# A change to a kernel

A Trainium2 kernel in raw Bass. Each change is traced through the code before it is run; then its result is given, and at the end why.

## The inputs

From the reference program:

~~~python
kernel_name = 'mk_gnn_resnorm_d1_gnn_r8_82d4e1'
~~~

The reference program's inputs, by name, type and shape:

~~~text
x: float32 [12500, 128]
src: int32 [200000]
dst: int32 [200000]
edge_attr_42: float32 [200000, 42]
edge_weight: float32 [200000]
node_vec: float32 [12500]
L0_gnn_w_rel1: float32 [10, 128, 128]
L0_gnn_root1: float32 [128, 128]
L0_gnn_b1: float32 [128]
L0_gnn_w_rel2: float32 [10, 128, 128]
L0_gnn_root2: float32 [128, 128]
L0_gnn_b2: float32 [128]
~~~

## The kernel

This version passes the check below. Parts that the changes do not touch are left out, as marked.

~~~python
import concourse.bass as bass
from concourse import mybir
from contextlib import ExitStack
F32 = mybir.dt.float32
BF16 = mybir.dt.bfloat16
I32 = mybir.dt.int32
U32 = mybir.dt.uint32
ALU = mybir.AluOpType
ACT = mybir.ActivationFunctionType
AX = mybir.AxisListType
N = 12500
E = 200000
C = 128
R = 10
MSG = 42
TYPE0 = 16
P = 128
GT = 8
# ... lines 19 to 29 left out
NBLOCK = -(-N // P)
# ... lines 31 to 38 left out
LASTE = E - (NGROUP - 1) * GE
LASTP = LASTE // GT
TE = U * GE
XR = 4
# ... lines 43 to 45 left out
def general_path(nc, ctx, branch_sems, x, src, dst, edge_attr, w_rel1, root1, b1, w_rel2, root2, b2, out, table1, table2,
# ... lines 47 to 49 left out
    with mem:
        def sb(name, shape, dt=F32):
            return mem.enter_context(nc.sbuf_tensor("g_" + name, shape, dt))
        def sem(name):
            shared = next(free, None)
            return ctx.enter_context(nc.semaphore("g_" + name)) if shared is None else shared
        ident = sb("ident", [P, P])
# ... lines 57 to 90 left out
        x_in = sb("x_in", [P, XR, C])
        h_s = sb("h_s", [P, 2, P])
        y_out = sb("y_out", [P, 2, RC])
        rows = sb("rows", [P, U, GT, C])
        wall = [rows[:, 0:2, :, :].rearrange("p s j c -> p (s j) c")[:, 0:R, :], sb("wall1", [P, R, C])]
        idx_s = sb("idx_s", [P, U, GT], U32)
        hit = sb("hit", [P, U, GT, W], BF16)
        hit_typ = sb("hit_typ", [P, U, GT, R], BF16)
# ... lines 99 to 107 left out
        S = room[:, 0:2 * GT * W].rearrange("p (q j w) -> p q j w", q=2, j=GT)
# ... lines 109 to 114 left out
        ps_agg = mem.enter_context(nc.psum_tensor("g_ps_agg", [P, 512], F32))
        ps_cnt = mem.enter_context(nc.psum_tensor("g_ps_cnt", [P, 512], F32))
        ps_y = [mem.enter_context(nc.psum_tensor(f"g_ps_y{k}", [P, 512], F32)) for k in range(3)]
# ... lines 118 to 129 left out
        attr_used = sem("attr_used")
# ... lines 131 to 139 left out
        x_loaded = [sem(f"x_loaded{r}") for r in range(XR)]
        xt_ready = sem("xt_ready")
        xt_done = sem("xt_done")
        y_ready = sem("y_ready")
        y_taken = sem("y_taken")
# ... lines 145 to 148 left out
        idx_ready = sem("idx_ready")
# ... lines 150 to 154 left out
        hit_ready = sem("hit_ready")
        cnt_ready = sem("cnt_ready")
        cnt_done = sem("cnt_done")
        S_ready = sem("S_ready")
        agg_ready = sem("agg_ready")
        agg_done = sem("agg_done")
        own = sem("own")
        held = sem("held")
# ... lines 163 to 185 left out
        def load_attr(eng, i, last=False, done=None):
# ... lines 187 to 276 left out
            def load_x(b, r):
                n = LASTN if isinstance(b, int) and b == NBLOCK - 1 else P
                sp.dma_start(x_in[0:n, r, :], x[bass.ds(b * P, n), :]).then_inc(x_loaded[r], 16)
# ... lines 280 to 365 left out
            def take_xt(b, q, n, used):
                act.wait_ge(xt_ready, b + 1)
                if used is not None:
                    act.wait_ge(root_ready, used)
                a_.copy(h_s[:, q, 0:n], ps_xt[q][:, 0:n]).then_inc(xt_done, 1)
# ... lines 371 to 407 left out
            def next_indices(l, i, s):
                act.wait_ge(agg_ready, i * U + (l * NGROUP + s + 1))
                if l == 0 and s == 0:
                    act.wait_ge(typed, i + 2)
                give_indices(i * U + (U + s), s)
            def relu(u, last=False):
                n = P + LASTN if last else 2 * P
                a_.activation(h_s[:, :, :].rearrange("p q n -> p (q n)")[:, 0:n], acc[:, bass.ds(u * (2 * P), n)],
                              ACT.Relu).then_inc(relu_done, 1)
# ... lines 417 to 445 left out
            def root_of_variance(u):
                act.wait_ge(fin_z, u + 2)
                a_.activation(std[:, :], mv[:, :, 1], ACT.Sqrt, bias=eps[:, 0:1]).then_inc(fin_std, 1)
# ... lines 449 to 474 left out
            def turn_x(w, r, n=P, first=False):
                w, r = w + r // XR, r % XR
                q = r % 2
                pe.wait_ge(x_loaded[r], w * 16 + 16)
                if not first:
                    pe.wait_ge(xt_done, w * XR + (r - 1))
                t_.transpose(ps_xt[q][:, 0:n], x_in[0:n, r, :], ident[0:n, 0:n]).then_inc(xt_ready, 1)
# ... lines 482 to 513 left out
            def count(slot):
                for j in range(GT):
                    last = t_.matmul(counts, lhsT=hit_typ[:, slot, j, :], rhs=hit[:, slot, j, :],
                                     start=(j == 0), stop=(j == GT - 1))
                return last
# ... lines 519 to 619 left out
        def general_dve(dve):
            v_ = nc.vector
            steps = [0]
            def link(ins):
                steps[0] += 1
                ins.then_inc(own, 1)
                dve.wait_ge(own, steps[0])
# ... lines 627 to 665 left out
            G_ = NGROUP
# ... lines 667 to 691 left out
            def bc1(ap, n, w):
                return ap.rearrange("p (u w) -> p u w", u=1).to_broadcast([P, n, w])
# ... lines 694 to 752 left out
            def add_counts(g):
                win = count_window(row_count, g)
                dve.wait_ge(cnt_ready, g + 1)
                dve.wait_ge(cnt_done, g + 1)
                v_.tensor_tensor(win, counts, win, ALU.add).then_inc(cnt_done, 1)
# ... lines 758 to 763 left out
            def make_S(i, s):
                return v_.tensor_tensor(S[:, s % 2, :, :], hit[:, s, :, :], bc(tiles(c_t, i * U + s), GT, W),
                                        ALU.mult)
            def add_sums(l, i, s):
                g = i * U + s
                base = dve.value_load(row_base[0:1, bass.ds(g, 1)], min_val=0, max_val=N - 1)
                dve.wait_ge(agg_ready, g + (l * NGROUP + 1))
                dve.wait_ge(agg_done, g + (l * NGROUP + 1))
                win = acc[:, bass.ds(base, W)]
                v_.tensor_tensor(win, sums, win, ALU.add).then_inc(agg_done, 1)
# ... lines 774 to 917 left out
PER = 7
LAPS = NBLOCK // PER
OCTS = 2 * NBLOCK
QUADS = 2 * OCTS
TPAD = 8 * OCTS
# ... lines 923 to 930 stand in the diff
HALFT = E - FULLT * P
NATF = (CHUNKS - 1) * P
OFFMAX = QWIN - TWIN
TOPMAX = RN - QWIN - 3 * P
# ... lines 935 to 939 left out
def gnn_kernel(nc, x, src, dst, edge_attr, w_rel1, root1, b1, w_rel2, root2, b2, out, table1, table2,
               type_row, row_scratch):
    ctx = ExitStack()
    with ctx:
        def sb(name, shape, dt=F32):
            return ctx.enter_context(nc.sbuf_tensor(name, shape, dt))
        def ps(name):
            return ctx.enter_context(nc.psum_tensor(name, [P, 512], F32))
        def sem(name):
            return ctx.enter_context(nc.semaphore(name))
# ... lines 950 to 955 left out
        turned = sem("turned")
# ... lines 957 to 963 left out
        held = sem("held")
# ... lines 965 to 967 left out
        attr_used = sem("attr_used")
        typ_step = sem("typ_step")
        typ_ready = sem("typ_ready")
        typ_turned = sem("typ_turned")
        typ_taken = sem("typ_taken")
# ... lines 973 to 981 stand in the diff
        fold_read = sem("fold_read")
        fold_done = sem("fold_done")
        x_loaded = [sem(f"x_loaded{k}") for k in range(PER)]
        xt_ready = sem("xt_ready")
        xt_taken = sem("xt_taken")
        rc_turned = sem("rc_turned")
        rc_step = sem("rc_step")
        rc_done = sem("rc_done")
        y_ready = sem("y_ready")
        y_taken = sem("y_taken")
# ... lines 992 to 998 left out
        fin_std = sem("fin_std")
# ... lines 1000 to 1007 stand in the diff
            nc, ctx, branch_sems, x, src, dst, edge_attr, w_rel1, root1, b1, w_rel2, root2, b2, out, table1, table2,
            type_row, row_scratch)
        ident = sb("ident", [P, P])
        iota_c = sb("iota_c", [P, TCOL])
# ... lines 1012 to 1016 left out
# ... lines 1017 to 1024 stand in the diff
        nat_d = sb("nat_d", [P, CHUNKS, P])
        nat_r = sb("nat_r", [P, CHUNKS, P])
        idx_t = sb("idx_t", [P, TPAD], U32)
# ... lines 1028 to 1036 stand in the diff
        flag_i = sb("flag_i", [1, 1], I32)
        sorted_p = sb("sorted_p", [P, 1])
# ... lines 1039 to 1041 left out
        typ_p = sb("typ_p", [P, 2 * GT])
# ... lines 1043 to 1055 stand in the diff
        x_in = sb("x_in", [P, PER, C])
        xt_s = sb("xt_s", [P, P])
        prod = sb("prod", [P, R + 4, C])
        z_s = sb("z_s", [P, C])
        h_s = sb("h_s", [P, C])
        o_s = sb("o_s", [P, C])
        stats = sb("stats", [P, 6])
        mv = sb("mv", [P, 2])
# ... lines 1064 to 1073 stand in the diff
        def laps(eng, singly=1):
            for start, end in [(0, 1), (1, LAPS - singly), *((n, n + 1) for n in range(LAPS - singly, LAPS))]:
                if end - start == 1:
                    yield start, start == 0, end == LAPS
# ... lines 1078 to 1088 left out
        def bc1(ap, n, w):
            return ap.rearrange("p (u w) -> p u w", u=1).to_broadcast([P, n, w])
# ... lines 1091 to 1137 left out
        def _(sp):
# ... lines 1139 to 1157 left out
            def load_x(l, b, k):
                n = block_rows(b)
                ap = (x, htab)[l]
                sp.dma_start(x_in[0:n, k, :], ap[bass.ds(b * P, n), :]).then_inc(x_loaded[k], 16)
# ... lines 1162 to 1169 left out
            for k in range(PER):
                load_x(0, k, k)
            sp.wait_ge(flags_done, 1)
            fast = sp.value_load(flag_i[0:1, 0:1], min_val=0, max_val=1)
            with sp.If(fast < 1):
# ... lines 1175 to 1180 stand in the diff
                    sp.dma_start(htab[bass.ds(b * P, n), :], h_s[0:n, :]).then_inc(h_saved, 16)
                for i, first, last in laps(sp, singly=2):
                    for k in range(PER):
                        s = i * PER + k
                        if not last:
                            sp.wait_ge(attr_used, s + 1)
# ... lines 1187 to 1198 stand in the diff
                for k in range(PER):
                    load_x(1, k, k)
                def load_resid(b):
                    n = block_rows(b)
                    sp.wait_ge(red_done, b + NBLOCK)
                    sp.dma_start(prod[0:n, R + 2, :], x[bass.ds(b * P, n), :]).then_inc(resid_in, 16)
                def save_out(b):
                    n = block_rows(b)
                    sp.wait_ge(fin_out, b + 1)
                    sp.dma_start(out[bass.ds(b * P, n), :], o_s[0:n, :]).then_inc(out_saved, 16)
# ... lines 1209 to 1221 stand in the diff
                sp.wait_ge(out_saved, 16 * NBLOCK)
        @blk.scalar
        def _(act):
            a_ = nc.scalar
# ... lines 1226 to 1247 left out
            with act.If(fast > 0):
                def give_indices(col, slot):
                    a_.copy(idx_s[:, slot, :], idx_t[:, bass.ds(col * GT, GT)]).then_inc(idx_ready, 1)
                def next_indices(l, i, o, last):
                    g = i * (2 * PER) + o
                    if last and o >= PER:
                        if l == 0:
                            act.wait_ge(agg_ready, g * 2 + 2)
                            give_indices(o - PER, o % PER)
                    else:
                        act.wait_ge(agg_ready, g * 2 + (l * QUADS + 2))
# ... lines 1259 to 1269 stand in the diff
                        act.wait_ge(h_saved, b * 16)
                    a_.activation(h_s[:, :], z_s[:, :], ACT.Relu).then_inc(relu_done, 1)
                def root_of_variance(b):
                    act.wait_ge(fin_z, b + 1)
                    a_.activation(std[:, :], mv[:, 1:2], ACT.Sqrt, bias=eps[:, 0:1]).then_inc(fin_std, 1)
                def take_block(l, b, at):
                    bb = b + l * NBLOCK
                    act.wait_ge(rc_done, bb + 1)
                    if not (l == 0 and isinstance(b, int) and b == 0):
                        act.wait_ge(red_done, bb)
                    for q in range(3):
                        act.wait_ge(y_ready, bb * 3 + (q + 1))
                        for c in range(min(4, R - 4 * q)):
                            r = 4 * q + c
# ... lines 1284 to 1318 stand in the diff
            pe.wait_ge(consts_done, NCONST)
            for n, nat in enumerate((nat_s, nat_r)):
                pe.wait_ge(nat_ready, n + 1)
                for q, bank in enumerate(tp_bank):
                    if n:
                        pe.wait_ge(turn_taken, q + 1)
                    for c in range(min(4, CHUNKS - 4 * q)):
                        ins = t_.transpose(bank[:, c * P:(c + 1) * P], nat[:, 4 * q + c, :], ident[:, :])
# ... lines 1327 to 1335 left out
            with pe.If(fast > 0):
                def turn_types(s):
                    pe.wait_ge(typ_ready, s + 1)
                    for h in range(2):
                        ins = t_.matmul(ps_misc[:, h * GT:(h + 1) * GT], lhsT=typ_a[:, h, :], rhs=pick[:, :],
                                        start=True, stop=True)
                    ins.then_inc(typ_turned, 1)
                def offsets(g):
                    _, off = nc.values_load_multi_w_load_instructions(
# ... lines 1345 to 1438 stand in the diff
            steps = [0]
            def link(ins):
                steps[0] += 1
                ins.then_inc(own, 1)
                dve.wait_ge(own, steps[0])
            v_.memset(nat_s[:, CHUNKS - 1, :].bitcast(I32), 0).then_inc(pad_set, 1)
# ... lines 1445 to 1451 left out
            for q, bank in enumerate(tp_bank):
                n = min(4 * P, TPAD - 4 * P * q)
                dve.wait_ge(turned, q + 1)
                ins = v_.tensor_copy(idx_t[:, 4 * P * q:4 * P * q + n], bank[:, 0:n])
                ins.then_inc(turn_taken, 1)
            dve.wait_ge(turn_taken, 4)
            dve.sem_inc(idx_done, 1)
            dve.wait_ge(dst_in, 48)
# ... lines 1460 to 1470 stand in the diff
                dve.wait_ge(turned, 4 + q + 1)
                v_.tensor_copy(rel_t[:, 4 * P * q:4 * P * q + n], bank[:, 0:n]).then_inc(turn_taken, 1)
            dve.wait_ge(turn_taken, 8)
            link(v_.memset(rel_t[:, TILES:TPAD], PADDST))
# ... lines 1475 to 1517 left out
            link(v_.tensor_copy(fourth[:, :], ident[:, 0:R]))
            for c in range(1, 4):
                link(v_.tensor_tensor(fourth[:, :], fourth[:, :], ident[:, 32 * c:32 * c + R], ALU.add))
            link(v_.tensor_tensor(p16[:, 8:16], p16[:, 8:16], p16[:, 0:8], ALU.mult))
# ... lines 1522 to 1528 stand in the diff
                                   *((s, 16) for s in attr_in + x_loaded), *((s, 16 * GT) for s in rows_in)):
                    dve.wait_ge(done, full)
# ... lines 1531 to 1539 stand in the diff
                    dve.wait_ge(attr_in[k], full)
                    a = attr[:, k, :, TYPE0:TYPE0 + R]
                    v_.tensor_reduce(out=amax[:, :], in_=a, op=ALU.max, axis=AX.X).then_inc(typ_step, 1)
                    dve.wait_ge(typ_step, s * 3 + 1)
                    v_.tensor_tensor(ahit[:, :, :], a, bc(amax[:, :], 2 * GT, R), ALU.is_equal).then_inc(attr_used, 1)
                    dve.wait_ge(attr_used, s + 1)
# ... lines 1546 to 1552 left out
                    for h in range(2):
                        t8 = typ_p[:, h * GT:(h + 1) * GT].rearrange("p (u j) -> p u j", u=1).to_broadcast([P, 16, GT])
                        ins = v_.scalar_tensor_tensor(out=typ_a[:, h, :].rearrange("p (a j) -> p a j", j=GT), in0=t8,
                                                      scalar=-float(R), in1=spread[:, :, :], op0=ALU.add, op1=ALU.mult)
                    ins.then_inc(typ_ready, 1)
                def take_types(s):
                    cols = bass.ds(s * (2 * GT), 2 * GT)
                    dve.wait_ge(typ_turned, s + 1)
                    v_.tensor_copy(typ_t[:, cols], ps_misc[:, 0:2 * GT])
                    v_.scalar_tensor_tensor(out=comb_t[:, cols], in0=rel_t[:, cols], scalar=float(R),
                                            in1=ps_misc[:, 0:2 * GT], op0=ALU.mult, op1=ALU.add
                                            ).then_inc(typ_taken, 1)
                def make_hits(g, sl):
                    cols = bass.ds(g * GT, GT)
                    v_.tensor_tensor(hit[:, sl, :, :], bc1(iota_w, GT, TWIN), bc(rel_t[:, cols], GT, TWIN),
                                     ALU.is_equal)
# ... lines 1569 to 1578 stand in the diff
                        pos_i[0:1, bass.ds(g * 2, 2)], engines=(DVE_,), min_val=0, max_val=RN - 1,
                        skip_runtime_bounds_check_because=IN_RANGE)
                    return pos
                def tile_places(g):
                    _, off = nc.values_load_multi_w_load_instructions(
# ... lines 1584 to 1608 stand in the diff
                    over, begin = ring[:, :, RN:RING], ring[:, :, 0:QWIN]
                    v_.tensor_tensor(cnt_ring[:, 0:QWIN], cnt_ring[:, 0:QWIN], cnt_ring[:, RN:RING], ALU.add)
                    v_.tensor_tensor(begin, begin, over, ALU.add).then_inc(fold_read, 1)
                    dve.wait_ge(fold_read, n + 1)
# ... lines 1613 to 1632 stand in the diff
                    dve.wait_ge(y_taken, bb * 3 + 6)
                    if l == 0:
                        if not (isinstance(b, int) and b == 0):
# ... lines 1636 to 1642 left out
                    v_.tensor_reduce(out=z_s[:, :], in_=prod[:, lo:hi, :].rearrange("p r o -> p o r"), op=ALU.add,
                                     axis=AX.X).then_inc(red_done, 1)
# ... lines 1645 to 1650 left out
                def normalise(b):
# ... lines 1652 to 1659 left out
                dve.wait_ge(bias_in, 32)
# ... lines 1661 to 1669 stand in the diff
                    for i, first, last in laps(dve):
# ... lines 1671 to 1715 stand in the diff
_INS = ['x', 'src', 'dst', 'edge_attr_42', 'L0_gnn_w_rel1', 'L0_gnn_root1', 'L0_gnn_b1',
# ... lines 1717 to 1736 left out
~~~

## The check

Each version is built for the chip and then run in the instruction-level simulator with its race detector on. The run must end, and the outputs must be finite and agree with the reference within bounds. A version can fail by a data race, a semaphore race, a deadlock, NaN or inf, wrong values, a read of memory that it has not written, or a refusal by the build. The simulator fills memory that was never written with NaN and refuses most reads of bytes that still belong to an earlier tile. The race detector takes semaphore waits and drains, with what follows from them, as order. Queue order serves between TensorE's matmuls and transposes, except in the row-tile case below; on another engine it does not order a compute instruction's write after an earlier compute instruction's read, whatever the distance. It also counts as data races, when nothing orders them, two engines on one PSUM bank and 32-partition quadrant, reads included; two matmuls from different row tiles of one tiling mode into one bank and quadrant; and two Pool instructions in which different Q7 cores both read or both write the same 16 partitions, the cores being counted from each operand's start partition. A wait on an engine's compute instruction covers its earlier compute instructions. Most reads of SBUF or PSUM bytes last written under another tensor's name are refused, padding included.

## Change 1, to the kernel above

~~~diff
--- before.py
+++ after.py
@@ -923,8 +923,10 @@
 CHUNKS = -(-TILES // P)
 TWIN = 14
 TCOL = TWIN * R
-QWIN = 51
+QWIN = 44
 QCOL = QWIN * R
+CCOL = QCOL
+RCOL = CCOL + 4 * TWIN
 RN = PER * P
 RING = RN + QWIN
 FULLT = E // P
@@ -973,9 +975,7 @@
         idx_ready = sem("idx_ready")
         rows_in = [sem(f"rows_in{k}") for k in range(PER)]
         hit_ready = sem("hit_ready")
-        cnt_ready = sem("cnt_ready")
-        cnt_half = sem("cnt_half")
-        cnt_taken = sem("cnt_taken")
+        cnt_step = sem("cnt_step")
         S_ready = sem("S_ready")
         agg_ready = sem("agg_ready")
         agg_taken = sem("agg_taken")
@@ -1000,8 +1000,7 @@
         fin_out = sem("fin_out")
         out_saved = sem("out_saved")
         NCONST = 10
-        branch_sems = [attr_used, typ_step, typ_ready, typ_turned, typ_taken, idx_ready, hit_ready, cnt_ready,
-                       cnt_half, cnt_taken, S_ready, agg_ready, agg_taken, fold_read, fold_done, xt_ready, xt_taken, rc_turned,
+        branch_sems = [attr_used, typ_step, typ_ready, typ_turned, typ_taken, idx_ready, hit_ready, cnt_step, S_ready, agg_ready, agg_taken, fold_read, fold_done, xt_ready, xt_taken, rc_turned,
                        rc_step, rc_done, y_ready, y_taken, ring_zeroed, red_done, relu_done, h_saved, resid_in,
                        fin_step, fin_z, fin_std, fin_out, out_saved]
         general_pool, general_sp, general_act, general_pe, general_dve = general_path(
@@ -1017,8 +1016,12 @@
         zero_b = sb("zero_b", [P, 512], BF16)
         zero_f = sb("zero_f", [P, 1])
         eps = sb("eps", [P, 1])
-        step_row = sb("step_row", [1, NBLOCK])
-        lap_row = sb("lap_row", [1, QUADS])
+        S = sb("S", [P, PER, GT, TCOL])
+        spare = S[:, :, :, :].rearrange("p a j c -> p (a j c)")
+        at = 2 * GT * TCOL
+        first_t, last_t, row_u = (spare[0:1, at + n * TPAD:at + (n + 1) * TPAD] for n in range(3))
+        lap_row = spare[0:1, at + 3 * TPAD:at + 3 * TPAD + QUADS]
+        step_row = spare[0:1, at + 3 * TPAD + QUADS:at + 3 * TPAD + QUADS + NBLOCK]
         iota_r = iota_c[:, 0:R]
         iota_w = iota_c[:, 0:TWIN]
         nat_s = sb("nat_s", [P, CHUNKS, P])
@@ -1028,9 +1031,6 @@
         rel_t = sb("rel_t", [P, TPAD])
         typ_t = sb("typ_t", [P, TPAD])
         comb_t = sb("comb_t", [P, TPAD])
-        first_t = sb("first_t", [1, TPAD])
-        last_t = sb("last_t", [1, TPAD])
-        row_u = sb("row_u", [1, TPAD])
         off_i = sb("off_i", [1, TPAD], I32)
         pos_i = sb("pos_i", [1, QUADS], I32)
         flag = sb("flag", [1, 8])
@@ -1043,13 +1043,13 @@
         typ_a = sb("typ_a", [P, 2, P], BF16)
         idx_s = sb("idx_s", [P, PER, GT], U32)
         rows = sb("rows", [P, PER, GT, C])
-        S = sb("S", [P, 2, GT, TCOL])
-        hit = sb("hit", [P, 2, GT, TWIN], BF16)
-        hit_typ = sb("hit_typ", [P, 2, GT, 32], BF16)
+        hit = sb("hit", [P, PER, GT, TWIN], BF16)
+        hit_typ = sb("hit_typ", [P, PER, GT, 32], BF16)
         ring = sb("ring", [P, R, RING])
         cnt_ring = sb("cnt_ring", [P, RING])
         fourth = sb("fourth", [P, R])
         rc_s = sb("rc_s", [P, R])
+        rc_t = sb("rc_t", [P, R])
         rc_all = sb("rc_all", [P, NBLOCK * R])
         wall = [sb(f"wall{l}", [P, R, C]) for l in range(2)]
         root = [sb(f"root{l}", [P, C]) for l in range(2)]
@@ -1064,10 +1064,8 @@
         std = sb("std", [P, 1])
         rstd = sb("rstd", [P, 1])
         PLANES = [(0, R + 2), (1, R + 4)]
-        ps_agg = [ps(f"ps_agg{q}") for q in range(2)]
+        ps_agg = [ps(f"ps_agg{q}") for q in range(4)]
         ps_y = [ps(f"ps_y{k}") for k in range(3)]
-        ps_iota = ps("ps_iota")
-        ps_cnt = ps("ps_cnt")
         ps_misc = ps("ps_misc")
         tp_bank = [*ps_y, ps_misc]
         htab = table2[0:N, :]
@@ -1175,6 +1173,11 @@
                 sp.wait_ge(clean, 1)
                 general_sp(sp)
             with sp.If(fast > 0):
+                def x_turned(l, b):
+                    if isinstance(b, int) and b == 0:
+                        sp.wait_ge(xt_ready, l + 1)
+                    else:
+                        sp.wait_ge(y_ready, b * 3 + l * (NBLOCK * 3))
                 def save_h(b):
                     n = block_rows(b)
                     sp.wait_ge(relu_done, b + 1)
@@ -1187,12 +1190,12 @@
                             if not isinstance(i, int):
                                 sp.sem_inc(held, 1)
                             load_attr(s + PER, k, last=isinstance(s, int) and s + PER == NBLOCK - 1)
-                        if not (first and k == 0):
-                            if not (last and k > 0):
-                                sp.wait_ge(xt_ready, s)
-                                load_x(0, s + (PER - 1), (k - 1) % PER)
-                        if not (first and k < 2):
-                            save_h(s - 2)
+                        if not (first and k == 0) and not (last and k > 0):
+                            x_turned(0, s - 1)
+                            load_x(0, s + (PER - 1), (k - 1) % PER)
+                        if not (first and k < 3):
+                            save_h(s - 3)
+                save_h(NBLOCK - 3)
                 save_h(NBLOCK - 2)
                 save_h(NBLOCK - 1)
                 sp.wait_ge(h_saved, 16 * NBLOCK)
@@ -1209,13 +1212,15 @@
                 for i, first, last in laps(sp):
                     for k in range(PER):
                         s = i * PER + k
-                        if not (first and k == 0):
-                            if not (last and k > 0):
-                                sp.wait_ge(xt_ready, s + NBLOCK)
-                                load_x(1, s + (PER - 1), (k - 1) % PER)
-                            load_resid(s - 1)
+                        if not (first and k == 0) and not (last and k > 0):
+                            x_turned(1, s - 1)
+                            load_x(1, s + (PER - 1), (k - 1) % PER)
                         if not (first and k < 2):
-                            save_out(s - 2)
+                            load_resid(s - 2)
+                        if not (first and k < 3):
+                            save_out(s - 3)
+                load_resid(NBLOCK - 2)
+                save_out(NBLOCK - 3)
                 load_resid(NBLOCK - 1)
                 save_out(NBLOCK - 2)
                 save_out(NBLOCK - 1)
@@ -1259,11 +1264,9 @@
                         if not isinstance(i, int):
                             act.sem_inc(held, 1)
                         give_indices(g + PER, o % PER)
-                def take_xt(l, b):
-                    act.wait_ge(xt_ready, b + (l * NBLOCK + 1))
-                    if not (l == 0 and isinstance(b, int) and b == 0):
-                        act.wait_ge(y_ready, b * 3 + l * NBLOCK * 3)
-                    a_.copy(xt_s[:, :], ps_misc[:, P:2 * P]).then_inc(xt_taken, 1)
+                def take_first_x(l):
+                    act.wait_ge(xt_ready, l + 1)
+                    a_.copy(xt_s[:, :], ps_y[2][:, 3 * C:4 * C]).then_inc(xt_taken, 1)
                 def relu(b):
                     act.wait_ge(red_done, b + 1)
                     if not (isinstance(b, int) and b == 0):
@@ -1284,35 +1287,32 @@
                             ins = a_.activation(prod[:, 2 + r, :], ps_y[q][:, c * C:(c + 1) * C], ACT.Copy,
                                                 scale=rc_s[:, r:r + 1])
                         if q == 2:
+                            if not (isinstance(b, int) and b == NBLOCK - 1):
+                                a_.copy(xt_s[:, :], ps_y[2][:, 3 * C:4 * C])
                             ins = a_.copy(prod[:, 1, :], ps_y[2][:, 2 * C:3 * C])
                         ins.then_inc(y_taken, 1)
                     a_.copy(ring[:, :, at * P:(at + 1) * P], zero_f[:, 0:1].rearrange("p (a u) -> p a u", a=1)
                             .to_broadcast([P, R, P])).then_inc(ring_zeroed, 1)
+                def finish(l, b):
+                    if l == 0:
+                        relu(b)
+                    else:
+                        root_of_variance(b)
                 for l in range(2):
+                    take_first_x(l)
                     for i, first, last in laps(act):
                         for k in range(PER):
                             s = i * PER + k
                             next_indices(l, i, 2 * k, last)
-                            if not (first and k == 0):
-                                take_xt(l, s - 1)
+                            if not (first and k < 3):
+                                finish(l, s - 3)
+                            next_indices(l, i, 2 * k + 1, last)
                             if not (first and k < 2):
-                                if l == 0:
-                                    relu(s - 2)
-                                else:
-                                    root_of_variance(s - 2)
-                            next_indices(l, i, 2 * k + 1, last)
-                            if not (first and k == 0):
-                                take_block(l, s - 1, (k - 1) % PER)
-                    take_xt(l, NBLOCK - 1)
-                    if l == 0:
-                        relu(NBLOCK - 2)
-                    else:
-                        root_of_variance(NBLOCK - 2)
-                    take_block(l, NBLOCK - 1, (NBLOCK - 1) % PER)
-                    if l == 0:
-                        relu(NBLOCK - 1)
-                    else:
-                        root_of_variance(NBLOCK - 1)
+                                take_block(l, s - 2, (k - 2) % PER)
+                    finish(l, NBLOCK - 3)
+                    for b in (NBLOCK - 2, NBLOCK - 1):
+                        take_block(l, b, b % PER)
+                        finish(l, b)
         @blk.tensor
         def _(pe):
             t_ = nc.tensor
@@ -1345,94 +1345,88 @@
                         off_i[0:1, bass.ds(g * GT, GT)], engines=(PE_,), min_val=0, max_val=OFFMAX,
                         skip_runtime_bounds_check_because=IN_RANGE)
                     return off
-                def count(g, sl):
-                    pe.wait_ge(hit_ready, g + 1)
-                    pe.wait_ge(cnt_taken, g + 1)
-                    for h in range(2):
-                        ins = t_.matmul(ps_cnt[:, h * 64:h * 64 + 4 * TWIN],
-                                        lhsT=hit_typ[:, sl, 4 * h:4 * h + 4, :].rearrange("p c r -> p (c r)"),
-                                        rhs=hit[:, sl, 4 * h:4 * h + 4, :].rearrange("p c w -> p (c w)"),
-                                        start=True, stop=True)
-                    ins.then_inc(cnt_ready, 1)
-                def aggregate(l, i, o, off, last):
+                def turn_counts(bank, at, k):
+                    return t_.matmul(bank[:, at:at + R], lhsT=cnt_ring[:, k * P:(k + 1) * P], rhs=fourth[:, :],
+                                     start=True, stop=True)
+                def count(bank, sl, h):
+                    t_.matmul(bank[:, CCOL:RCOL],
+                              lhsT=hit_typ[:, sl, 4 * h:4 * h + 4, :].rearrange("p c r -> p (c r)"),
+                              rhs=hit[:, sl, 4 * h:4 * h + 4, :].rearrange("p c w -> p (c w)"),
+                              start=True, stop=True)
+                def aggregate(l, i, o, off, last, rc=None):
                     g = i * (2 * PER) + (l * OCTS + o)
                     pe.wait_ge(S_ready, g + 1)
                     pe.wait_ge(rows_in[o % PER], rows_there(l, i, o, last))
                     for h in range(2):
+                        bank = ps_agg[o % 2 * 2 + h]
                         pe.wait_ge(agg_taken, g * 2 + (h + 1))
-                        t_.matmul(ps_agg[h][:, 0:QCOL], lhsT=zero_b[:, 0:P], rhs=zero_b[:, 0:QCOL],
+                        if l == 0:
+                            if h == 0:
+                                pe.wait_ge(hit_ready, g + 1)
+                            count(bank, o % PER, h)
+                            if h == 0 and rc is not None:
+                                pe.wait_ge(agg_taken, rc[1] + 4)
+                                turn_counts(bank, RCOL, rc[0])
+                        t_.matmul(bank[:, 0:QCOL], lhsT=zero_b[:, 0:P], rhs=zero_b[:, 0:QCOL],
                                   start=True, stop=False)
                         for c in range(4):
                             j = 4 * h + c
-                            ins = t_.matmul(ps_agg[h][:, bass.ds(off[j] * R, TCOL)], lhsT=rows[:, o % PER, j, :],
-                                            rhs=S[:, o % 2, j, :], start=False, stop=(c == 3))
+                            ins = t_.matmul(bank[:, bass.ds(off[j] * R, TCOL)], lhsT=rows[:, o % PER, j, :],
+                                            rhs=S[:, o % PER, j, :], start=False, stop=(c == 3))
                         ins.then_inc(agg_ready, 1)
-                def turn_x(l, b, k, types=None):
-                    pe.wait_ge(x_loaded[k], (b - k) // PER * 16 + (l * LAPS + 1) * 16 if isinstance(b, int) else
-                               l * LAPS * 16 + types[1] * 16 + 16)
-                    pe.wait_ge(xt_taken, b + (l * NBLOCK + 1))
-                    if l == 0 and types[0] is not None:
-                        pe.wait_ge(typ_taken, types[0])
-                    t_.transpose(ps_misc[:, P:2 * P], x_in[:, k, :], ident[:, :]).then_inc(xt_ready, 1)
-                def turn_counts(b, k, octs):
-                    pe.wait_ge(xt_taken, b + 2)
-                    pe.wait_ge(cnt_taken, octs + 1)
-                    pe.sem_inc(held, 1)
-                    t_.matmul(ps_misc[:, 300:300 + R], lhsT=cnt_ring[:, k * P:(k + 1) * P], rhs=fourth[:, :],
-                              start=True, stop=True).then_inc(rc_turned, 1)
-                def transform(l, b, k, quads):
+                def turn_x(k, there):
+                    pe.wait_ge(x_loaded[k], there)
+                    return t_.transpose(ps_y[2][:, 3 * C:4 * C], x_in[:, k, :], ident[:, :])
+                def transform(l, b, k, quads, there=None):
                     bb = b + l * NBLOCK
-                    pe.wait_ge(agg_taken, quads + (l * QUADS + 2))
+                    pe.wait_ge(agg_taken, quads + (l * QUADS + 4))
                     for q in range(3):
                         pe.wait_ge(y_taken, bb * 3 + (q + 1))
+                        if q == 2 and isinstance(b, int) and b == 0:
+                            pe.wait_ge(xt_taken, l + 1)
+                        if q == 2 and there is not None:
+                            turn_x((k + 1) % PER, there)
                         for c in range(min(4, R - 4 * q)):
                             r = 4 * q + c
                             ins = t_.matmul(ps_y[q][:, c * C:(c + 1) * C], lhsT=ring[:, r, k * P:(k + 1) * P],
                                             rhs=wall[l][:, r, :], start=True, stop=True)
                         if q == 2:
-                            pe.wait_ge(xt_taken, bb + 2)
                             ins = t_.matmul(ps_y[q][:, 2 * C:3 * C], lhsT=xt_s[:, :], rhs=root[l][:, :],
                                             start=True, stop=True)
                         ins.then_inc(y_ready, 1)
                 for l in range(2):
                     if l == 0:
                         turn_types(0)
+                        pe.wait_ge(typ_taken, 1)
+                        turn_types(1)
                     else:
                         pe.wait_ge(rc_done, NBLOCK)
+                        pe.wait_ge(y_taken, NBLOCK * 3 + 3)
+                    turn_x(0, l * (LAPS * 16) + 16).then_inc(xt_ready, 1)
                     pe.wait_ge(weights_in[l], 32)
                     for i, first, last in laps(pe):
                         for k in range(PER):
                             s = i * PER + k
-                            more = l == 0 and not (last and k == PER - 1)
-                            if more:
-                                if first and k < 2:
-                                    pe.wait_ge(typ_taken, s + 1)
-                                else:
-                                    pe.wait_ge(rc_done, s - 1)
-                                turn_types(s + 1)
-                            elif l == 0:
-                                pe.wait_ge(rc_done, s - 1)
-                            for h in range(2):
-                                o = 2 * k + h
-                                off = offsets(i * (2 * PER) + o)
-                                if l == 0:
-                                    count(i * (2 * PER) + o, o % 2)
-                                aggregate(l, i, o, off, last)
-                                if h == 0 and not (first and k == 0):
-                                    turn_x(l, s - 1, (k - 1) % PER,
-                                           (s + 2 if more else s + 1, i if k > 0 else i - 1))
-                            if not (first and k == 0):
-                                if k == 1 and not first:
-                                    pe.wait_ge(fold_done, i + l * (LAPS - 1))
-                                if l == 0:
-                                    turn_counts(s - 1, (k - 1) % PER, s * 2 + 1)
-                                transform(l, s - 1, (k - 1) % PER, s * 4 + 2)
-                    if l == 0:
-                        pe.wait_ge(rc_done, NBLOCK - 1)
-                    turn_x(l, NBLOCK - 1, PER - 1, (None, LAPS - 1))
-                    if l == 0:
-                        turn_counts(NBLOCK - 1, PER - 1, OCTS)
-                    transform(l, NBLOCK - 1, PER - 1, QUADS)
+                            behind = not (first and k < 2)
+                            if l == 0 and not (last and k >= PER - 2):
+                                pe.wait_ge(typ_taken, s + 2)
+                                turn_types(s + 2)
+                            if k == 2 and not first:
+                                pe.wait_ge(fold_done, i + l * (LAPS - 1))
+                            off = offsets(i * (2 * PER) + 2 * k)
+                            aggregate(l, i, 2 * k, off, last, ((k - 2) % PER, s * 4 - 2) if behind else None)
+                            if behind:
+                                transform(l, s - 2, (k - 2) % PER, s * 4 - 2,
+                                          (i if k > 0 else i - 1) * 16 + (l * LAPS * 16 + 16))
+                            off = offsets(i * (2 * PER) + 2 * k + 1)
+                            aggregate(l, i, 2 * k + 1, off, last)
+                    for b in (NBLOCK - 2, NBLOCK - 1):
+                        if l == 0:
+                            pe.wait_ge(agg_taken, QUADS + 4)
+                            if b == NBLOCK - 1:
+                                pe.wait_ge(rc_done, b)
+                            turn_counts(ps_misc, 300, b % PER).then_inc(rc_turned, 1)
+                        transform(l, b, b % PER, QUADS, (l + 1) * LAPS * 16 if b < NBLOCK - 1 else None)
         @blk.vector
         def _(dve):
             v_ = nc.vector
@@ -1460,11 +1454,10 @@
             link(v_.tensor_copy(nat_d[:, :, :], nat_d[:, :, :].bitcast(I32)))
             v_.tensor_tensor(nat_r[:, :, :], nat_d[:, :, :], nat_d[:, :, 0:1].to_broadcast([P, CHUNKS, P]),
                              ALU.subtract).then_inc(nat_ready, 1)
-            rising = S[:, :, :, :].rearrange("p a j c -> p (a j c)")[:, 0:CHUNKS * (P - 1)]
+            rising = spare[:, 0:CHUNKS * (P - 1)]
             rising = rising.rearrange("p (k c) -> p k c", k=CHUNKS)
             link(v_.tensor_tensor(rising, nat_d[:, :, 1:P], nat_d[:, :, 0:P - 1], ALU.is_ge))
-            link(v_.tensor_reduce(out=sorted_p[:, 0:1], in_=S[:, :, :, :].rearrange("p a j c -> p (a j c)")
-                                  [:, 0:CHUNKS * (P - 1)], op=ALU.min, axis=AX.X))
+            link(v_.tensor_reduce(out=sorted_p[:, 0:1], in_=spare[:, 0:CHUNKS * (P - 1)], op=ALU.min, axis=AX.X))
             dve.sem_inc(nat_ready, 1)
             for q, bank in enumerate(tp_bank):
                 n = min(4 * P, TPAD - 4 * P * q)
@@ -1522,7 +1515,6 @@
             link(v_.tensor_reduce(out=pm[:, 0:1], in_=p16[:, 8:16], op=ALU.add, axis=AX.X))
             link(v_.tensor_scalar(spread[:, :, :], bc(iota_c[:, 0:16], 16, GT), pm[:, 0:1], -1.0, ALU.is_equal,
                                   ALU.mult))
-            link(v_.tensor_copy(ps_iota[:, 0:TCOL], iota_c[:, :]))
             fast = dve.value_load(flag_i[0:1, 0:1], min_val=0, max_val=1)
             with dve.If(fast < 1):
                 for done, full in ((weights_in[0], 32), (weights_in[1], 32), (bias_in, 32), (ring_clear, 1),
@@ -1531,9 +1523,7 @@
                 dve.sem_inc(clean, 1)
                 general_dve(dve)
             with dve.If(fast > 0):
-                dve.sem_inc(agg_taken, 2)
-                dve.sem_inc(cnt_taken, 1)
-                dve.sem_inc(xt_taken, 1)
+                dve.sem_inc(agg_taken, 4)
                 dve.sem_inc(y_taken, 3)
                 dve.sem_inc(ring_zeroed, 4)
                 def make_types(s, use, k, full):
@@ -1569,10 +1559,8 @@
                     v_.tensor_tensor(hit_typ[:, sl, :, 0:R],
                                      bc1(iota_r, GT, R), bc(typ_t[:, cols], GT, R), ALU.is_equal
                                      ).then_inc(hit_ready, 1)
-                def make_S(l, g, sl):
-                    if not (l == 0 and isinstance(g, int) and g < 2):
-                        dve.wait_ge(agg_ready, g * 2 + (l * QUADS - 2))
-                    v_.tensor_tensor(S[:, sl, :, :], bc1(ps_iota[:, 0:TCOL], GT, TCOL),
+                def make_S(g, sl):
+                    v_.tensor_tensor(S[:, sl, :, :], bc1(iota_c[:, :], GT, TCOL),
                                      bc(comb_t[:, bass.ds(g * GT, GT)], GT, TCOL), ALU.is_equal).then_inc(S_ready, 1)
                 def places(g):
                     _, pos = nc.values_load_multi_w_load_instructions(
@@ -1584,25 +1572,36 @@
                         off_i[0:1, bass.ds(g * GT, GT)], engines=(DVE_,), min_val=0, max_val=OFFMAX,
                         skip_runtime_bounds_check_because=IN_RANGE)
                     return off
-                def add_counts(g, pos, off):
+                def add_counts(q, bank, h, pos, off):
+                    dve.wait_ge(cnt_step, q)
+                    for c in range(4):
+                        win = cnt_ring[32 * c:32 * c + R, bass.ds(pos[h] + off[4 * h + c], TWIN)]
+                        at = CCOL + c * TWIN
+                        ins = v_.tensor_tensor(win, bank[32 * c:32 * c + R, at:at + TWIN], win, ALU.add)
+                    ins.then_inc(cnt_step, 1)
+                def take_counts(b, k, turned):
+                    v_.tensor_scalar(rc_t[:, :], turned, 1.0, None, ALU.max).then_inc(rc_step, 1)
+                    v_.memset(cnt_ring[:, k * P:(k + 1) * P], 0.0)
+                    dve.wait_ge(rc_step, b * 3 + 1)
+                    v_.reciprocal(rc_t[:, :], rc_t[:, :]).then_inc(rc_step, 1)
+                    dve.wait_ge(rc_step, b * 3 + 2)
+                    dve.sem_inc(held, 1)
+                    v_.tensor_copy(rc_all[:, bass.ds(b * R, R)], rc_t[:, :]).then_inc(rc_step, 1)
+                def add_oct(l, i, o, behind, k):
+                    g = i * (2 * PER) + o
+                    pos = places(g)
+                    off = tile_places(g) if l == 0 else None
                     for h in range(2):
-                        if h == 0:
-                            dve.wait_ge(cnt_ready, g + 1)
-                            dve.wait_ge(cnt_taken, g + 1)
-                        else:
-                            dve.wait_ge(cnt_half, g + 1)
-                        for c in range(4):
-                            win = cnt_ring[32 * c:32 * c + R, bass.ds(pos[h] + off[4 * h + c], TWIN)]
-                            at = h * 64 + c * TWIN
-                            ins = v_.tensor_tensor(win, ps_cnt[32 * c:32 * c + R, at:at + TWIN], win, ALU.add)
-                        ins.then_inc(cnt_taken if h else cnt_half, 1)
-                def add_sums(l, g, pos):
-                    for h in range(2):
-                        q = g * 2 + (l * QUADS + h)
+                        q = g * 2 + h
+                        bank = ps_agg[o % 2 * 2 + h]
+                        dve.wait_ge(agg_taken, q + (l * QUADS + 4))
+                        dve.wait_ge(agg_ready, q + (l * QUADS + 1))
+                        if l == 0:
+                            add_counts(q, bank, h, pos, off)
+                            if h == 0 and behind is not None:
+                                take_counts(behind, (k - 2) % PER, bank[:, RCOL:RCOL + R])
                         win = ring[:, :, bass.ds(pos[h], QWIN)]
-                        dve.wait_ge(agg_taken, q + 2)
-                        dve.wait_ge(agg_ready, q + 1)
-                        v_.tensor_tensor(win, ps_agg[h][:, 0:QCOL].rearrange("p (n r) -> p r n", r=R), win, ALU.add
+                        v_.tensor_tensor(win, bank[:, 0:QCOL].rearrange("p (n r) -> p r n", r=R), win, ALU.add
                                          ).then_inc(agg_taken, 1)
                 def fold(l, i):
                     n = i + (l * (LAPS - 1) - 1)
@@ -1613,20 +1612,13 @@
                     v_.memset(cnt_ring[:, RN:RING], 0.0)
                     v_.memset(over, 0.0).then_inc(fold_done, 1)
                     dve.wait_ge(fold_done, n + 1)
-                def reciprocals(l, b, k):
+                def give_reciprocals(l, b):
                     bb = b + l * NBLOCK
                     dve.wait_ge(y_taken, bb * 3 + 3)
-                    cols = bass.ds(b * R, R)
                     if l == 0:
-                        dve.wait_ge(rc_turned, b + 1)
-                        v_.tensor_scalar(rc_s[:, :], ps_misc[:, 300:300 + R], 1.0, None, ALU.max).then_inc(rc_step, 1)
-                        dve.wait_ge(rc_step, b * 2 + 1)
-                        v_.reciprocal(rc_s[:, :], rc_s[:, :]).then_inc(rc_step, 1)
-                        dve.wait_ge(rc_step, b * 2 + 2)
-                        v_.memset(cnt_ring[:, k * P:(k + 1) * P], 0.0)
-                        v_.tensor_copy(rc_all[:, cols], rc_s[:, :]).then_inc(rc_done, 1)
-                    else:
-                        v_.tensor_copy(rc_s[:, :], rc_all[:, cols]).then_inc(rc_done, 1)
+                        dve.wait_ge(rc_step, b * 3 + 3)
+                    dve.sem_inc(held, 1)
+                    v_.tensor_copy(rc_s[:, :], rc_all[:, bass.ds(b * R, R)]).then_inc(rc_done, 1)
                 def add_up(l, b):
                     bb = b + l * NBLOCK
                     lo, hi = PLANES[l]
@@ -1661,9 +1653,12 @@
                 make_types(0, 0, 0, 16)
                 make_types(1, 0, 1, 16)
                 take_types(0)
+                make_types(2, 0, 2, 16)
                 dve.wait_ge(typ_taken, 1)
-                make_hits(0, 0)
-                make_S(0, 0, 0)
+                for o in range(2):
+                    make_hits(o, o)
+                    make_S(o, o)
+                take_types(1)
                 for l in range(2):
                     if l == 1:
                         dve.wait_ge(ring_zeroed, NBLOCK + 4)
@@ -1671,45 +1666,45 @@
                         for k in range(PER):
                             s = i * PER + k
                             if k == 1 and not first:
-                                dve.wait_ge(agg_taken, s * 4 + (l * QUADS + 2))
+                                dve.wait_ge(agg_taken, s * 4 + (l * QUADS + 4))
                                 if l == 0:
-                                    dve.wait_ge(cnt_taken, s * 2 + 1)
+                                    dve.wait_ge(cnt_step, s * 4)
                                 fold(l, i)
+                            if l == 0:
+                                dve.wait_ge(typ_taken, s + 2 if not (last and k == PER - 1) else NBLOCK)
+                                if not (last and k >= PER - 2):
+                                    take_types(s + 2)
                             for h in range(2):
                                 o = 2 * k + h
-                                g = i * (2 * PER) + o
-                                end = last and o == 2 * PER - 1
-                                if not end:
-                                    if h and l == 0:
-                                        dve.wait_ge(typ_taken, s + 2)
+                                g = i * (2 * PER) + o + 2
+                                if not (last and k == PER - 1):
                                     if l == 0:
-                                        make_hits(g + 1, (o + 1) % 2)
-                                    make_S(l, g + 1, (o + 1) % 2)
+                                        make_hits(g, (o + 2) % PER)
+                                    make_S(g, (o + 2) % PER)
                                 elif l == 0:
-                                    make_S(1, 0, 0)
-                                if h == 0 and l == 0 and not (last and k == PER - 1):
-                                    take_types(s + 1)
-                                pos = places(g)
-                                if l == 0:
-                                    add_counts(g, pos, tile_places(g))
+                                    make_S(h, h)
                                 if h == 0:
                                     dve.wait_ge(ring_zeroed, s + (l * NBLOCK + 1))
-                                add_sums(l, g, pos)
+                                add_oct(l, i, o, s - 2 if h == 0 and not (first and k < 2) else None, k)
                                 if h == 0:
-                                    if l == 0 and not (last and k >= PER - 2):
-                                        ahead, full = (k + 2) % PER, (k + 2) // PER
-                                        tail = isinstance(i, int) and i * PER + k + 2 == NBLOCK - 1
-                                        make_types(s + 2, None, ahead, (i + full) * 16 + (32 if tail else 16))
                                     if not (first and k < 2):
-                                        add_up(l, s - 2)
-                            if not (first and k == 0):
-                                reciprocals(l, s - 1, (k - 1) % PER)
-                            if l == 1 and not (first and k < 2):
-                                normalise(s - 2)
-                    add_up(l, NBLOCK - 2)
-                    if l == 1:
-                        normalise(NBLOCK - 2)
-                    reciprocals(l, NBLOCK - 1, PER - 1)
+                                        give_reciprocals(l, s - 2)
+                                    if l == 0 and not (last and k >= PER - 3):
+                                        ahead, full = (k + 3) % PER, (k + 3) // PER
+                                        tail = isinstance(i, int) and i * PER + k + 3 == NBLOCK - 1
+                                        make_types(s + 3, None, ahead, (i + full) * 16 + (32 if tail else 16))
+                                    if not (first and k < 3):
+                                        add_up(l, s - 3)
+                            if l == 1 and not (first and k < 3):
+                                normalise(s - 3)
+                    for b in (NBLOCK - 2, NBLOCK - 1):
+                        if l == 0:
+                            dve.wait_ge(rc_turned, b - (NBLOCK - 3))
+                            take_counts(b, b % PER, ps_misc[:, 300:300 + R])
+                        give_reciprocals(l, b)
+                        add_up(l, b - 1)
+                        if l == 1:
+                            normalise(b - 1)
                     add_up(l, NBLOCK - 1)
                     if l == 1:
                         normalise(NBLOCK - 1)
~~~

### Trace

1. Hunks in order.
   - Constants: `QWIN` 51→44, new `CCOL`, `RCOL`.
   - Semaphores: three count semaphores become `cnt_step`; `branch_sems` shrinks to match.
   - SBUF: `S` grows to 7 slots and also holds `first_t`, `last_t`, `row_u`, `lap_row`, `step_row`; `hit` and `hit_typ` get 7 slots; `rc_t` is new.
   - PSUM: `ps_agg` has 4 banks; `ps_iota`, `ps_cnt` go.
   - SP: `x_turned`; `save_h`, `load_resid`, `save_out` one step later.
   - ACT: `take_first_x`, xt copy inside `take_block`, `finish`, blocks two steps behind.
   - PE: counts and turned counts share the `ps_agg` banks; x is turned into `ps_y[2]`; transform sits between the two octs.
   - DVE: `rising` through `spare`; `make_S` loses its wait and reads `iota_c`; `add_oct`, `take_counts`, `give_reciprocals`; types taken a step earlier.

2. Sizes. NBLOCK=98, LAPS=14, OCTS=196, QUADS=392, TPAD=1568, CHUNKS=13. QCOL=440, RCOL=496, and turned counts end at 506 ≤ 512. The largest sum offset is OFFMAX·10+140 = 300+140 = 440, so sums never touch counts. `spare` has 7840 elements: `at`=2240, rows end at 6944, `lap_row` at 7336, `step_row` at 7434. `rising` needs 13·127=1651 < 2240. Everything fits and nothing overlaps.

3. SBUF. Growth: S +22400, hit +1120, hit_typ +2560, rc_t +40; rings −308; removed rows −20776; net +5036 bytes. Large printed buffers: nat 19968, four TPAD tables 25088, off_i 6272, pos_i 1568, rows 28672, S 31360, ring 37600, cnt_ring 3760, rc_all 3920, walls 10240, roots 1024, x_in 3584, prod 7168, hit and hit_typ 5152, zero_b 1024, ident and iota 1072. With `attr` taken as 7·16·42·4=18816 these make 206288. Known small ones (typ_a, idx_s, xt_s, z/h/o and so on) add about 3 KB, and the unprinted ones look like small masks. The estimate is about 210.7 KB against the about 208 KiB usable that the Trainium skill's SBUF page gives. Declarations are partly left out, so this is not exact; no overflow is shown. PSUM: 4+3+1 = 8 banks, exactly full.

4. Do S slots overwrite the setup rows too early? The two prelude calls fill slots 0 and 1, elements 0..2239, below `at`. Slot 2 is written only in the loop, after the branch load. The setup readers are left out; the printed offsets and positions come from `off_i` and `pos_i`, separate tensors. No late read is visible.

5. Slot reuse without the old `make_S` wait. At oct o, DVE writes slot (o+2)%7, last used by oct o−5. `add_oct` for that oct waited `agg_ready` for both halves, and PE's counts and matmuls precede those increments. A lap has 14 octs, so slots agree across laps. At the last step of l=0, `make_S(h, h)` fills slots 0 and 1, last read by o=7 and o=8 and long finished. S_ready is 2+194+2 = 198 when l=1 waits for 197 and 198. Closed.

6. One bank for counts and sums. Per half PE issues count (start), perhaps turn_counts (start), the zero matmul (start) over 0:440, then accumulations. The PSUM page says `first_mm` clears bits, not data, so columns 440..505 keep their values, and the zero matmul sets bits in 0:440 before the adds. No later start falls inside the open group. Counts land block-diagonally at partitions 32c, columns CCOL+14c, exactly what `add_counts` reads. The zero rows R..31 of `hit_typ` come from a memset not printed.

7. Bank reuse. `agg_taken` starts at 4. PE waits q+1, so quad q−4, the bank's previous user, is done. DVE reads counts, turned counts and sums before its increment, and reads only after `agg_ready` ≥ q+1. No collision.

8. cnt_ring. Is the unincremented memset in `take_counts` ordered before later adds? The reciprocal after it increments `rc_step`, and `dve.wait_ge(rc_step, b * 3 + 2)` covers it. PE's turn_counts waits `agg_taken` ≥ 4s+2, so octs through 2s−2 are in; block s−2 has 64 nodes of slack on average, the same as the old schedule (block s−1 after oct 2s). DVE may meanwhile add oct 2s−1, at other columns. The memset follows `agg_ready`, which follows turn_counts. `rc_t` is rewritten only after `give_reciprocals` waited b·3+3.

9. Fold. At k=1 DVE folds, giving `fold_done` = i+13l; PE waits for just that at k=2, before turning and transforming slot 0. At k=1 PE transforms slot 6 (768..895), while the fold touches 0..43 and 896..939.

10. x path. Block 0 is turned into `ps_y[2]` columns 384:512; ACT copies it, and PE's first q=2 waits `xt_taken` l+1. At l=1 PE first waits `y_taken` 297 = 3+294, so the bank is free. For block b, q=2 waits `y_taken` 3b+3, hence ACT has taken block b−1 and copied `xt_s` (the copy precedes the increment). ACT overwrites `xt_s` only after `y_ready` 3b+3, when PE has read it. Reload: block B is turned during transform(B−1), when `y_ready` reaches 3B, which is what `x_turned` waits. Load counts: s=9 (i=1,k=2) needs slot 1 at 32; the end needs slot 6 at 224 or 448. Correct.

11. Types. Prelude: turn 0, take 0, turn 1 (PE waits `typ_taken` 1), take 1. At step 0 PE turns 2 after `typ_taken` 2, and `make_types(2)` is already issued. Middle step s: make s+3, take s+2, hits for s+1 after `typ_taken` s+2. Last: s=94 makes 97, s=95 takes 97, s=96 and 97 wait for 98. The inner wait guarding `typ_a` is left out; back-to-back makes 0 and 1 already depended on it, and if it asks for `typ_turned` the order above supplies it.

12. Deadlock at middle step s. PE: aggregate 2s needs oct 2s−1's S from before; transform s−2 needs block s−3 taken, which ACT does at step s−1 with DVE's reciprocals from step s−1. DVE: oct 2s, give s−2 (`y_taken` for s−3), add_up s−3. ACT: finish s−3 needs that add_up, then take_block s−2 needs `rc_done` s−1 and `red_done` s−2, both just produced. `ring_zeroed` s+1 needs blocks up to s−4, taken at step s−2. SP at l=1 loads residual s−3 at step s−1 after add_up s−4, before add_up s−3 needs it. No cycle.

13. Tail. PE turns counts 96 into `ps_misc` after `agg_taken` 396, past the last type read; 97 waits `rc_done` 97, after DVE read 96. DVE waits `rc_turned` 1 and 2. give 96, add_up 95, ACT take 96, give 97, add_up 96, take 97, add_up 97 chain forward. SP saves 95, 96, 97 and loads residuals 96, 97 in matching order.

14. `QWIN`=44: four tiles hold 512 edges, near 32 nodes at 16 per node; a wider span would have to go to the general branch, whose test is unprinted.

15. Weighing. No fault is met in the printed lines. The riskiest new access is the counts and turned counts inside the sum bank; the data survives the zero matmul's start, and `agg_taken` q+1 guards the bank. Residual doubt is SBUF space and unprinted setup on the moved rows. The forecast is a pass.

Verdict before the run: it passes the check (chance of passing: 81 in 100).

### Result

The version passed the check. It also gave the right result on a Trainium2 chip.

## Why change 1 passed

A near version failed with a data race:

~~~text
PsumBankConflict: PSUM bank conflict (core 0): PE WRITE(ps_y2) and the earlier Activation READ(ps_y2) both use PSUM bank 6, partitions 0-31, and nothing orders them: the earlier instruction is Activation instruction #10 and engine PE is only synchronized with Activation instructions through #9.
Prior Instruction I-4581 : ACT TensorCopy wait:S[xt_ready]>=1 out=[dt.float32@xt_s_set:[[128, 128], [1, 128]]] in=[dt.float32@ps_y2_set+384:[[512, 128], [1, 128]]]  update:S[xt_taken]++1
[cut]
~~~

From that version to this one:

~~~diff
--- before.py
+++ after.py
@@ -1383,4 +1383,6 @@
                     for q in range(3):
                         pe.wait_ge(y_taken, bb * 3 + (q + 1))
+                        if q == 2 and isinstance(b, int) and b == 0:
+                            pe.wait_ge(xt_taken, l + 1)
                         if q == 2 and there is not None:
                             turn_x((k + 1) % PER, there)
@@ -1390,6 +1392,4 @@
                                             rhs=wall[l][:, r, :], start=True, stop=True)
                         if q == 2:
-                            if isinstance(b, int) and b == 0:
-                                pe.wait_ge(xt_taken, l + 1)
                             ins = t_.matmul(ps_y[q][:, 2 * C:3 * C], lhsT=xt_s[:, :], rhs=root[l][:, :],
                                             start=True, stop=True)
~~~

The tightest place is `ps_y[2]`. It now holds the turned x in columns 384:512, beside relation products and the root product. For every block after the first, `pe.wait_ge(y_taken, bb * 3 + (q + 1))` at `q == 2` shows that ACT finished the reads of `ps_y` in the previous block's `take_block`, whose copy of x into `xt_s` precedes its increment.

For block 0 that wait proves nothing about `take_first_x`. In the first layer it is met by `dve.sem_inc(y_taken, 3)`, in the second by layer 0's increments. Only `pe.wait_ge(xt_taken, l + 1)` orders the bank there, and it stands before `turn_x` and the relation matmuls.

The near version had the same wait after both, just before the root matmul. It protected the read of `xt_s` but not the bank. The message names ACT's copy from `ps_y2_set+384` to `xt_s_set`, a PE write to `ps_y2`, bank 6, partitions 0-31. The excerpt does not print PE's instruction; it is likely the `turn_x` transpose, which is the first write to that bank in block 0's `transform`.

The deciding rule is in the PSUM page and the check: two engines on one bank and 32-partition quadrant need an order, reads included, even at different columns.

The four rotating `ps_agg` banks are kept apart by `agg_taken` and `agg_ready`.

The trace in hindsight. The forecast was right. Step 10 decided it: block 0's `q == 2` waits `xt_taken`, and later blocks rest on `y_taken`. The step omits that the wait must precede `turn_x` and the relation matmuls, the point on which the near version failed; step 15 ranked the count columns riskier. One clause of step 12 is false: `aggregate` of oct 2s waits `S_ready` for the S of oct 2s itself, not of oct 2s−1, and DVE makes it at oct 2s−2, so the conclusion of no cycle stands.

Step 3's total near 210.7 KB rested on unprinted declarations. Steps 4, 6, 11 and 14 leaned on left-out setup readers, the `hit_typ` memset, the guard on `typ_a` and the branch test. The pass settles that the kernel fits and that no fault from steps 4, 6 and 11 showed in the runs made; it does not show the branch test of step 14. Which branch the passing run took is not printed, but the near version's message names the fast branch's copy into `xt_s_set`.

To carry over. When a handover value moves into a PSUM bank that other matmuls also write, check that the first block's wait on the reader stands before every write to that bank, because a seeded counter may satisfy the usual wait.
